# A change to a kernel

A Trainium2 kernel in raw Bass. Each change is traced through the code before it is run; then its result is given, and at the end why.

## The inputs

From the reference program:

~~~python
kernel_name = 'mk_adaln_d2_jaxref_r4_bd8e20'
~~~

The reference program's inputs, by name, type and shape:

~~~text
L0_attn_x: float32 [4, 1024, 256]
L0_attn_Wq: float32 [256, 256]
L0_attn_bq: float32 [256]
L0_attn_Wk: float32 [256, 256]
L0_attn_bk: float32 [256]
L0_attn_Wv: float32 [256, 256]
L0_attn_bv: float32 [256]
L0_attn_Wbeta: float32 [16, 256]
L0_attn_bbeta: float32 [16]
L0_attn_Wo: float32 [256, 256]
L0_attn_bo: float32 [256]
L0_attn_wq_conv: float32 [256, 4]
L0_attn_bq_conv: float32 [256]
L0_attn_wk_conv: float32 [256, 4]
L0_attn_bk_conv: float32 [256]
L0_attn_wv_conv: float32 [256, 4]
L0_attn_bv_conv: float32 [256]
L0_attn_norm_w: float32 [16]
L0_ffn_router_w: float32 [256, 16]
L0_ffn_wg_r: float32 [16, 256, 64]
L0_ffn_wu_r: float32 [16, 256, 64]
L0_ffn_wd_r: float32 [16, 64, 256]
L0_ffn_wg_s: float32 [2, 256, 128]
L0_ffn_wu_s: float32 [2, 256, 128]
L0_ffn_wd_s: float32 [2, 128, 256]
L0_c: float32 [4, 256]
L0_wmod: float32 [256, 1536]
L1_attn_W_in: float32 [256, 256]
L1_attn_b_in: float32 [256]
L1_attn_W_qkva: float32 [2048, 256]
L1_attn_b_qkva: float32 [2048]
L1_attn_W_y: float32 [256, 512]
L1_attn_b_y: float32 [256]
L1_attn_W_out: float32 [256, 256]
L1_attn_b_out: float32 [256]
L1_attn_h0_re: float32 [8, 32, 32]
L1_attn_h0_im: float32 [8, 32, 32]
L1_ffn_uzman_embeddings: float32 [8, 256]
L1_ffn_W1: float32 [8, 256, 1024]
L1_ffn_b1: float32 [8, 1024]
L1_ffn_W2: float32 [8, 1024, 256]
L1_ffn_b2: float32 [8, 256]
L1_ffn_onbellek_durumu: float32 [8]
L1_c: float32 [4, 256]
L1_wmod: float32 [256, 1536]
~~~

## The kernel

This version passes the check below. Parts that the changes do not touch are left out, as marked.

~~~python
import itertools
from contextlib import ExitStack
import numpy as np
import concourse.bass as bass
from concourse import mybir
F32 = mybir.dt.float32
I32 = mybir.dt.int32
U32 = mybir.dt.uint32
ALU = mybir.AluOpType
ACT = mybir.ActivationFunctionType
AX = mybir.AxisListType
P = 128
B, L, D = 4, 1024, 256
KC = D // P
SEG = 128
NSEG = L // SEG
NT = B * SEG
H0, HD0, TAPS = 16, 16, 4
PAST = TAPS - 1
HC = P // HD0
# ... lines 21 to 26 left out
HG = 2
# ... lines 28 to 44 left out
EXPERT_LOADS = [(w, e, half) for e in range(E1) for w in range(2) for half in range(2)]
LOADS = EXPERT_AT + len(EXPERT_LOADS)
CH = 32
ARENA = 22544
NCH = SEG // CH
# ... lines 50 to 55 left out
    at = 0
# ... lines 57 to 64 left out
    at = 0
# ... lines 66 to 73 left out
class Signal:
    def __init__(self, handle, rest, nxt, pre):
        self.handle, self.rest, self.nxt, self.pre, self.count = handle, rest, nxt, pre, 0
    def base(self, seg):
        return self.rest * max(seg, 0) + self.nxt * min(max(seg + 1, 0), NSEG) + self.pre * min(max(seg - PRE, 0), NSEG)
def build(nc, ins, out):
    with ExitStack() as ctx:
# ... lines 81 to 98 left out
        before = sb("before", [P, P])
# ... lines 100 to 132 left out
        H3 = sb("H3", [P, HG, B, 3, HD1])
# ... lines 134 to 146 left out
        arena = sb("arena", [P, ARENA])
        def carve(offset, shape):
            n = int(np.prod(shape[1:]))
            flat = arena[0:shape[0], offset:offset + n]
            assert offset + n <= ARENA, (offset, n)
            names = "abcdef"[:len(shape) - 1]
            view = flat if len(shape) == 2 else flat.rearrange(
                f"p ({' '.join(names)}) -> p {' '.join(names)}",
                **{k: v for k, v in zip(names, shape[1:])})
            return view, offset + n
        X_next, _ = carve(9216, [P, B, D])
        hT_next, _ = carve(10240, [P, KC, B, SEG])
        PX, _ = carve(13312, [P, KC, B, PAST + SEG])
        KpT, _ = carve(13312, [P, KC, B, SEG])
        Kc, _ = carve(14360, [P, KC, B, SEG])
        Vc, _ = carve(15384, [P, KC, B, SEG])
        sq, _ = carve(16408, [P, 2, KC, B, SEG])
        EXP, _ = carve(0, [P, 4, KC, B, SEG])
        Q_next, _ = carve(0, [P, KC, B, SEG])
        XX, _ = carve(4096, [P, 2, NCH, H0, HD0])
        WT, _ = carve(6144, [P, KC, NCH, SEG])
        Zc, _ = carve(7168, [P, KC, NCH, P])
        S_add, _ = carve(8192, [P, KC, B, P])
        On, _ = carve(9216, [P, KC, B, HC, HD0])
        oT, _ = carve(11264, [P, KC, B, SEG])
        Osq, _ = carve(18456, [P, KC, B, HC, HD0])
        q_norm, _ = carve(20088, [P, KC, B, HC])
        Nsub, _ = carve(14000, [P, 2, CH, CH])
        sub_prod, _ = carve(16048, [P, 2, CH * CH])
        Usub, _ = carve(20480, [P, 2, CH, CH])
        o = 0
        hid0, o = carve(o, [P, TILES0, B, SEG])
        sg0, o = carve(o, [P, 2, B, SEG])
        combT, o = carve(o, [E0, B, SEG])
        lg, o = carve(o, [P, 12, B, E0])
        sm, o = carve(o, [P, 16, B])
        o = 0
        V3, o = carve(o, [P, B, H1, 3, HD1])
        y2T, o = carve(o, [P, 4, B, SEG])
        uT = y2T[:, 0:KC]
        Q3a, o = carve(o, [P, 3, B, SEG])
        Q3b, o = carve(o, [P, 3, B, SEG])
        K2a, o = carve(o, [P, 2, B, SEG])
        TTa, o = carve(o, [P, 2, NT])
        TTb, o = carve(o, [P, 2, NT])
        wide_T, o = carve(o, [P, 2, NT])
        y3T = Q3a[:, 0:KC]
        Q3s, TTs = (Q3a, Q3b), (TTa, TTb)
        y2_flat = y2T[:, :, :, :].rearrange("p k b t -> p (k b t)")
        wides = (wide_T, y2_flat[:, 0:2 * NT].rearrange("p (r t) -> p r t", r=2))
        totals, _ = carve(22528, [P, HG, 2, B])
        def level_table(hg, lev):
            n = NT >> lev
            if lev == LEVELS:
                return totals[:, hg]
            return TTs[hg] if lev == 0 else wides[hg][:, :, NT - 2 * n:NT - n]
        K2s = (K2a, xn[:, :, :].rearrange("p b d -> p (b d)").rearrange("p (r b t) -> p r b t", r=2, b=B))
# ... lines 204 to 209 stand in the diff
        score_pairs = ([score[:, 2 * i:2 * i + 2] for i in range(2)],
                       [ring[:, 3 * i:3 * i + 2, :].rearrange("p h (b r t) -> p h b r t", b=B, r=2) for i in range(2)])
        nears = [v.rearrange("p (h b r t) -> p h b r t", h=HP, b=B, r=2)
                 for v in (h_tok[:, :, :].rearrange("p b d -> p (b d)"), y2_flat[:, 2 * NT:4 * NT])]
        Hx, o = carve(o, [P, B, 2, HP, 2 * HD1])
        KTs = [k2[:, :, :, :].rearrange("p r b t -> p (r b t)").rearrange("p (b r c) -> p b r c", b=B, r=2) for k2 in K2s]
        sqh, _ = carve(12288, [P, KC, B, SEG])
        rt, o = carve(19480, [P, 16, B, E1])
        rs, o = carve(o, [P, 24, B])
        o = 0
        w1, o = carve(o, [P, 2, 2, SLOT])
        w2, o = carve(o, [P, 2, 2, SLOT])
        b1, o = carve(o, [P, 2, HT1])
        b2, o = carve(o, [P, 2, D])
        h_rows, o = carve(o, [P, 2, 2, D])
        h_cols, o = carve(o, [P, 2, KC, T1])
        hid1, o = carve(o, [P, 2, HT1, T1])
        y_rows, o = carve(o, [P, 2, 2, D])
        plan, o = carve(o, [P, 8, TILES1 * E1])
        zeros, o = carve(o, [P, 2, D])
        x_of, o = carve(o, [P, 3, B, D])
        o = 0
        y_of, o = carve(o, [P, 3, 2, B, D])
        mixed, o = carve(o, [P, 3, B, D])
        bank = [ctx.enter_context(nc.psum_tensor(f"bank{i}", [P, 512], F32)) for i in range(8)]
        signals = []
        def signal(name, rest=0, nxt=0, pre=0):
            s = Signal(ctx.enter_context(nc.semaphore(name)), rest, nxt, pre)
            signals.append(s)
            return s
        tables_in = signal("tables_in")
        silu_done = signal("silu_done")
        mod_cols = signal("mod_cols")
        mod_rows = signal("mod_rows")
        mod_rows_taken = signal("mod_rows_taken")
        emb_sq = signal("emb_sq")
        emb_sum = signal("emb_sum")
        emb_root = signal("emb_root")
        started = signal("started")
        seg_open = signal("seg_open")
        x_in = signal("x_in", rest=16)
        x_next_in = signal("x_next_in", pre=16)
        x_out = signal("x_out", rest=16)
        ring_in = [signal(f"ring_in{i}", rest=16 * len(range(i, EXPERT_AT, SLOTS))) for i in range(SLOTS)]
        h_out = signal("h_out", rest=16 * 2 * B)
        n_out = signal("n_out", nxt=16)
        n_in = signal("n_in", nxt=32)
        u_out = signal("u_out", nxt=16)
        u_in = signal("u_in", nxt=64)
        dve_step = signal("dve_step", rest=198, nxt=13, pre=36)
        pre_var = signal("pre_var", pre=1)
        pre_rows = signal("pre_rows", pre=1)
        rank_read = signal("rank_read", rest=1)
# ... lines 263 to 268 left out
        sub_ok = signal("sub_ok", nxt=1)
        sub_mul = signal("sub_mul", nxt=62)
# ... lines 271 to 284 left out
        a_ok = signal("a_ok", rest=16)
# ... lines 286 to 292 left out
        pos_ok = signal("pos_ok", rest=1)
# ... lines 294 to 318 left out
        scored = signal("scored", rest=16)
# ... lines 320 to 357 left out
        zeroed = signal("zeroed", rest=6)
        k_ready = signal("k_ready", rest=14)
        key_part = signal("key_part", rest=28)
# ... lines 361 to 379 left out
        def up(s, who=None):
            s.count += 1
            if who is not None:
                last[who] = s
            return s.handle, 1
# ... lines 385 to 387 left out
        def counted(seg, mine):
            for s in mine:
                assert s.count == s.base(seg + 1)
        def turns(turn):
            for seg in range(PRE, NSEG):
                turn(seg, seg >= 0, -1 <= seg < NSEG - 1, seg + 2 < NSEG)
# ... lines 394 to 410 left out
        def _(sp):
# ... lines 412 to 420 left out
            for g in range(HG):
                for b in range(B):
                    sp.dma_start(H3[:, g, b, 1:3], ins["h0"][:, g]).then_inc(tables_in.handle, 16)
            def turn(seg, rest, nxt, pre):
                def at(s, k):
                    return s.handle, s.base(seg) + k
                if seg == PRE:
                    sp.wait_ge(started.handle, 4)
                    sp.sem_inc(seg_open.handle, 1)
                def load_next():
                    sp.dma_start(X_next, x_seg[seg + 2:seg + 3].rearrange("a p b d -> (a p) b d")).then_inc(*up16(x_next_in))
                if pre and not rest:
                    if nxt:
                        sp.wait_ge(pre_tr.handle, pre_tr.base(seg - 1) + KC)
# ... lines 435 to 451 left out
                if rest:
                    here = x_seg[seg:seg + 1]
                    sp.wait_ge(x_out.handle, x_out.base(seg))
                    if seg > 0:
                        sp.wait_ge(xn_ok.handle, xn_ok.base(seg - 1) + 3)
# ... lines 457 to 459 left out
                if nxt:
# ... lines 461 to 464 left out
                    for half in range(2):
                        src = n_d[2 * half:2 * half + 2].rearrange("c s g t -> g (c s) t")
                        sp.dma_start(Nsub[64 * half:64 * half + 64].rearrange("p c s t -> p (c s) t"), src)\
# ... lines 468 to 480 left out
                if pre and rest:
                    sp.wait_ge(*at(k_ready, 1))
                    sp.wait_ge(*at(q_ready, 2 * HG + 1))
                    load_next()
                if rest:
                    sp.wait_ge(*at(x_done, 6))
                    sp.dma_start(x_d[seg:seg + 1].rearrange("a p b d -> (a p) b d"), X[:, :, :]).then_inc(*up16(x_out))
                counted(seg, [x_in, x_next_in, x_out, n_out, n_in, u_out, u_in, *ring_in])
# ... lines 489 to 547 left out
        def _(act):
            me = "act"
            NTAB = 16 * (len(TABLES) + 6 + HG * B)
# ... lines 551 to 557 left out
            def turn(seg, rest, nxt, pre):
                def at(s, k):
                    return s.handle, s.base(seg) + k
                def settle():
                    s = last[me]
                    act.wait_ge(s.handle, s.count)
                if seg == PRE:
# ... lines 565 to 637 left out
                if rest:
# ... lines 639 to 655 left out
                    for hg in range(HG):
                        Q3, K2, TT = Q3s[hg], K2s[hg], TTs[hg]
                        for c in range(6):
                            n = hg * 6 + c
                            act.wait_ge(*at(plane_mm, n + 1))
                            dst = TT[:, c, 0:NT] if c < 2 \
# ... lines 662 to 683 left out
                    def lay_middle(hg):
                        act.wait_ge(*at(scored, 2 * (INNER + 1) + hg + 1))
# ... lines 686 to 692 left out
                    def lay_far(hg):
                        act.wait_ge(*at(scored, 2 * LEVELS + hg + 1))
# ... lines 695 to 709 left out
                    act.wait_ge(*at(zeroed, 2))
                    fill_state(0)
                    act.wait_ge(*at(zeroed, 6))
                    for hg in range(HG):
                        lay_near(hg)
                    for hg in range(HG):
                        lay_middle(hg)
                    for hg in range(HG):
                        lay_far(hg)
                    act.wait_ge(*at(k_ready, HG * LEVELS))
                    act.wait_ge(*at(q_ready, HG * (STEPS + 1)))
# ... lines 721 to 802 left out
                counted(seg, [pre_root, pre_hT, k_root, q_root, ln_root, hT_ok, px_ok, beta_ok, root, sq_ok, par_ok, k_tok_ok, v_tok_ok,
# ... lines 804 to 807 left out
            for i in range(TILES1):
                for pair in range(HT1 // 2):
# ... lines 810 to 812 left out
                    for half in range(2):
                        t = 2 * pair + half
                        ins_ = act.activation(hid1[:, i % 2, t], bank[pair][:, half * T1:(half + 1) * T1], ACT.Gelu,
# ... lines 816 to 818 left out
        def _(dve):
            me = "dve"
            NTAB = 16 * (len(TABLES) + 6 + HG * B)
# ... lines 822 to 879 left out
            def turn(seg, rest, nxt, pre):
                def at(s, k):
                    return s.handle, s.base(seg) + k
                def settle():
                    s = last[me]
                    dve.wait_ge(s.handle, s.count)
                def step(ins_):
                    ins_.then_inc(*up(dve_step, me))
                    settle()
                def norm_sums(rows_, ready):
                    if me in last:
                        settle()
# ... lines 892 to 898 left out
                def norm_rows(rows_, out_, done):
                    step(dve.reciprocal(ln_rstd[:, :], ln_std[:, :]))
                    for b in range(B):
                        ins_ = dve.tensor_scalar(out_[:, b, :], rows_[:, b, :], ln_mv[:, b, 0:1], ln_rstd[:, b:b + 1],
                                                 ALU.subtract, ALU.mult)
# ... lines 904 to 913 left out
                def residual(n, banks, blk, which, bias):
                    for j in range(2):
                        two = slice(2 * j, 2 * j + 2)
                        dve.wait_ge(*at(res, 2 * n + j + 1))
                        y = bank[banks[j]][:, :].rearrange("p (b d) -> p b d", b=2)
                        g = gates[:, blk, which, two]
                        if bias is None:
                            step(dve.tensor_tensor(xn[:, two], y, g, ALU.mult))
                        else:
                            step(dve.tensor_tensor(xn[:, two], y, row(bias).unsqueeze(1).to_broadcast([P, 2, D]),
                                                   ALU.add))
                            step(dve.tensor_tensor(xn[:, two], xn[:, two], g, ALU.mult))
                        dve.tensor_tensor(X[:, two], X[:, two], xn[:, two], ALU.add).then_inc(*up(x_done, me))
                if seg == PRE:
# ... lines 928 to 930 left out
                def substitute(first, end):
                    for t in range(first, end):
                        for c in range(2):
                            part = sub_prod[:, c, 0:t * t].rearrange("p (j s) -> p j s", s=t)
                            dve.wait_ge(*at(sub_mul, 2 * (t - 1) + c + 1))
                            dve.tensor_reduce(Usub[:, c, 0:t, t], part, AX.X, ALU.add).then_inc(*up(sub_sum, me))
                    settle()
                def chunk_rows(c):
                    q = slice(CH * c, CH * c + CH)
                    for k in range(KC):
                        dve.wait_ge(*at(ws_mm, KC * c + k + 1))
                        dve.tensor_tensor(Zc[q, k].rearrange("p j (h e) -> p j h e", e=HD0),
                                          XX[q, 0, :, k * HC:(k + 1) * HC],
                                          bank[6 + k][q, :].rearrange("p (j h e) -> p j h e", j=NCH, e=HD0), ALU.subtract)\
# ... lines 945 to 951 left out
                def conv(i, first, end):
# ... lines 953 to 958 left out
                    else:
                        settle()
# ... lines 961 to 973 left out
                    if end == TAPS:
                        settle()
# ... lines 976 to 1034 left out
                if rest:
# ... lines 1036 to 1062 left out
                    dve.tensor_tensor(lg[:, 0], logits, wide(sm[:, 0], E0), ALU.subtract).then_inc(*up(logit_sub, me))
# ... lines 1064 to 1107 left out
                    def take_scores(hg, k):
# ... lines 1109 to 1113 left out
                        for h in range(HP):
                            if k == 0:
                                dst = near_score[:, h].rearrange("p b r (n m) -> p (b r) n m", m=m)
                            else:
                                dst = near_score[:, h].rearrange("p b r (n two m) -> p (b r) n two m", two=2, m=m)[:, :, :, 1]
# ... lines 1119 to 1122 left out
                    def state_step(hg):
                        total = level_table(hg, LEVELS)
                        dve.wait_ge(*at(r_mm, hg + 1))
                        settle()
# ... lines 1127 to 1136 left out
                        dve.tensor_scalar(H3[:, hg, :, 0], H3[:, hg, :, 2], -1.0, None, ALU.mult)\
                           .then_inc(*up(state_ok, me))
                    for hg in range(HG):
                        Q3, TT = Q3s[hg], TTs[hg]
                        a2 = TT[:, :, 0:NT]
                        dve.wait_ge(*at(plane_ok, 6 * hg + 2))
                        settle()
                        step(dve.tensor_tensor(t1[:, :, :], a2, a2, ALU.mult))
                        dve.tensor_tensor(t1[:, 0], t1[:, 0], t1[:, 1], ALU.add).then_inc(*up(mag_ok, me))
                        dve.wait_ge(*at(plane_ok, 6 * hg + 4))
                        dve.tensor_scalar(Q3[:, 0], Q3[:, 2], -1.0, None, ALU.mult).then_inc(*up(q_ready, me))
                        settle()
                        step(dve.tensor_scalar(t1[:, 1], t1[:, 0], 1.0, None, ALU.add))
                        step(dve.reciprocal(t1[:, 1], t1[:, 1]))
                        if hg == 0:
                            values()
                        dve.wait_ge(*at(mag_root, hg + 1))
                        step(dve.tensor_tensor(t1[:, 0], t2[:, 0], t1[:, 1], ALU.mult))
                        dve.tensor_tensor(a2, a2, twice(t1[:, 0]), ALU.mult).then_inc(*up(a_ok, me))
                        settle()
                    for hg in range(HG):
                        Q3, TT = Q3s[hg], TTs[hg]
                        q2 = Q3[:, 1:3].rearrange(flat)
                        step(dve.tensor_tensor(t1[:, :, :], q2, twice(TT[:, 0, 0:NT]), ALU.mult))
                        step(dve.tensor_tensor(t2[:, :, :], Q3[:, 0:2].rearrange(flat), twice(TT[:, 1, 0:NT]), ALU.mult))
                        dve.wait_ge(*at(scored, hg + 1))
                        step(dve.tensor_tensor(q2, t1[:, :, :], t2[:, :, :], ALU.add))
                        dve.tensor_scalar(Q3[:, 0], Q3[:, 2], -1.0, None, ALU.mult).then_inc(*up(q_ready, me))
                        dve.wait_ge(*at(zeroed, 3))
                        take_scores(hg, 0)
                        settle()
                    for lev, hg in itertools.product(range(LEVELS), range(HG)):
                        Q3 = Q3s[hg]
                        m = 1 << lev
                        nb = SEG // (2 * m)
                        n = NT >> lev
                        w = level_table(hg, lev).rearrange("p r (j two) -> p r j two", two=2)
                        wider = level_table(hg, lev + 1)
                        ta, tb = t1[:, :, 256:256 + n // 2], t2[:, :, 256:256 + n // 2]
                        half = "p r b (n two m) -> p r (b n) two m"
                        Tb = w[:, :, :, 0]
                        def over(v):
                            return v.unsqueeze(1).unsqueeze(3).to_broadcast([P, 2, B * nb, m])
                        def tmp(t):
                            return t[:, :, 0:NT // 2].rearrange("p r (n m) -> p r n m", m=m)
                        q_hi = Q3[:, 1:3].rearrange(half, two=2, m=m)[:, :, :, 1]
                        q_lo = Q3[:, 0:2].rearrange(half, two=2, m=m)[:, :, :, 1]
                        dve.tensor_tensor(tmp(t1), q_hi, over(Tb[:, 0]), ALU.mult).then_inc(*up(dve_step, me))
                        dve.tensor_tensor(tmp(t2), q_lo, over(Tb[:, 1]), ALU.mult).then_inc(*up(dve_step, me))
                        dve.tensor_tensor(ta, w[:, :, :, 0], twice(w[:, 0, :, 1]), ALU.mult).then_inc(*up(dve_step, me))
                        step(dve.tensor_tensor(tb, w[:, :, :, 0], twice(w[:, 1, :, 1]), ALU.mult))
                        dve.tensor_tensor(wider[:, 0], ta[:, 0], tb[:, 1], ALU.subtract)
                        dve.tensor_tensor(wider[:, 1], ta[:, 1], tb[:, 0], ALU.add).then_inc(*up(a_ok, me))
                        settle()
# ... lines 1191 to 1196 stand in the diff
                    if pre:
                        next_norm()
                    for hg in range(HG):
                        state_step(hg)
                    residual(2, (0, 1), 1, 0, "b_out")
                    layer_norm(2)
                elif nxt:
                    next_norm()
                    dve.wait_ge(*at(n_in, n_in.nxt))
                    substitute(1, CH)
                    dve.sem_inc(*up(sub_ok))
                elif pre:
                    next_norm()
                if pre:
                    conv(0, 0, TAPS)
                if rest:
                    dve.wait_ge(*at(hT_ok, 3))
                    dve.tensor_tensor(sqh[:, :, :, :], hT[:, :, :, :], hT[:, :, :, :], ALU.mult).then_inc(*up(hsq_ok, me))
                if pre:
                    conv(1, 0, 2)
                if nxt:
                    chunk_rows(0)
                if pre:
                    conv(1, 2, 3)
                if nxt:
                    chunk_state(0)
                if pre:
                    conv(1, 3, TAPS)
                if nxt:
                    chunk_rows(1)
                    chunk_state(1)
                    chunk_rows(2)
                if pre:
                    conv(2, 0, 1)
                if nxt:
                    chunk_state(2)
                if rest:
                    sim = rt[:, 0]
                    dve.wait_ge(*at(router, 2))
                    dve.tensor_copy(rs[:, 0], bank[0][:, 32:36]).then_inc(*up(rt_var, me))
                    step(dve.tensor_copy(sim, bank[0][:, 0:B * E1].rearrange("p (b e) -> p b e", b=B)))
                if pre:
                    conv(2, 1, 2)
                if nxt:
                    chunk_rows(3)
                if pre:
                    conv(2, 2, 3)
                if nxt:
                    chunk_state(3)
                if pre:
                    conv(2, 3, TAPS)
                if rest:
                    step(dve.tensor_scalar(rt[:, 1], sim, -1.0, None, ALU.mult))
                    pick(rs[:, 2], rt[:, 2], rt[:, 1], None, const("up8"), rt[:, 3], rt[:, 4], rs[:, 3])
                    dve.wait_ge(*at(rt_root, 1))
                    step(dve.tensor_scalar(rs[:, 4], rs[:, 1], 1e-8, None, ALU.add))
                    step(dve.reciprocal(rs[:, 5], rs[:, 4]))
                    step(dve.tensor_tensor(rt[:, 5], sim, emb_rnorm[:, :].unsqueeze(1).to_broadcast([P, B, E1]), ALU.mult))
                    step(dve.tensor_tensor(rt[:, 5], rt[:, 5], wide(rs[:, 5], E1), ALU.mult))
                    step(dve.tensor_scalar(rt[:, 6], row("cache").unsqueeze(1).to_broadcast([P, B, E1]), 0.1, None,
                                           ALU.mult))
                    step(dve.tensor_tensor(rt[:, 5], rt[:, 5], rt[:, 6], ALU.add))
                    def flat2(v):
                        return v.rearrange("p b e -> p (b e)")
                    step(dve.scalar_tensor_tensor(flat2(rt[:, 5]), flat2(rt[:, 2]), -1e30, flat2(rt[:, 5]),
                                                  ALU.mult, ALU.add))
                    pick(rs[:, 6], rt[:, 7], rt[:, 5], sim, const("rev8"), rt[:, 3], rt[:, 4], rs[:, 3])
                    step(dve.scalar_tensor_tensor(flat2(rt[:, 8]), flat2(rt[:, 7]), -1e30, flat2(rt[:, 5]),
                                                  ALU.mult, ALU.add))
                    pick(rs[:, 7], rt[:, 9], rt[:, 8], sim, const("rev8"), rt[:, 3], rt[:, 4], rs[:, 3])
                    step(dve.tensor_tensor(rt[:, 11], rt[:, 7], rt[:, 9], ALU.add))
                    dve.sem_inc(*up(hot_ok))
                    dve.tensor_tensor(rs[:, 10], rs[:, 7], rs[:, 6], ALU.subtract).then_inc(*up(rt_gap, me))
                if pre:
                    scaled_keys()
                if nxt:
                    delta_out()
                if rest:
                    dve.wait_ge(*at(rank_mm, 1))
                    ranks = rt[:, 14:16].rearrange("p a b e -> p (a b e)")[:, 0:(B + 1) * E1]
                    settle()
                    dve.tensor_copy(ranks, bank[1][:, 0:(B + 1) * E1]).then_inc(*up(rank_read, me))
                    settle()
                    step(dve.tensor_tensor(rt[:, 12], ranks[:, 0:B * E1].rearrange("p (b e) -> p b e", b=B),
                                           next_row[:, :].unsqueeze(1).to_broadcast([P, B, E1]), ALU.add))
                    step(dve.tensor_tensor(rt[:, 13], rt[:, 12], rt[:, 7], ALU.mult))
                    step(dve.tensor_reduce(rs[:, 15], rt[:, 13], AX.X, ALU.add))
                    step(dve.tensor_tensor(rt[:, 13], rt[:, 12], rt[:, 9], ALU.mult))
                    step(dve.tensor_reduce(rs[:, 16], rt[:, 13], AX.X, ALU.add))
                    pos = rs[:, 15:17]
                    dve.tensor_copy(pos_now[:, :], pos.rearrange("p k b -> p (k b)")).then_inc(*up(pos_ok, me))
                    this = slice(seg, seg + 1)
                    step(dve.tensor_copy(where[:, this].rearrange("p s k b -> p (s k b)"), pos.rearrange("p k b -> p (k b)")))
                    dve.wait_ge(*at(rt_exp, 1))
                    step(dve.tensor_scalar(rs[:, 12], rs[:, 11], 1.0, None, ALU.add))
                    step(dve.reciprocal(rs[:, 13], rs[:, 12]))
                    step(dve.tensor_tensor(rs[:, 14], rs[:, 11], rs[:, 13], ALU.mult))
                    step(dve.tensor_copy(share[:, this].rearrange("p s k b -> p (s k b)"),
                                         rs[:, 13:15].rearrange("p k b -> p (k b)")))
                    step(dve.tensor_tensor(next_row[:, :], next_row[:, :], ranks[:, B * E1:], ALU.add))
                if pre:
                    query_norms()
                settle()
# ... lines 1300 to 1306 stand in the diff
            def plan_step(ins_):
                planned[0] += 1
                ins_.then_inc(dve_step.handle, 1)
                dve.wait_ge(dve_step.handle, dve_step.base(NSEG) + planned[0])
            dve.wait_ge(started.handle, 4 * (NSEG - PRE) + 4)
            plan_step(dve.memset(zeros, 0.0))
            nums = plan[:, 0].rearrange("p (a i) -> p a i", i=TILES1)
            count, tiles, end = plan[:, 1, 0:E1], plan[:, 1, E1:2 * E1], plan[:, 1, 2 * E1:3 * E1]
            wide = plan[:, 2]
            expert, first, dummy, local, safe, h_row = [nums[:, a] for a in range(6)]
            shift, jump = plan[:, 1, 3 * E1:4 * E1], plan[:, 1, 4 * E1:5 * E1]
            plan_step(dve.tensor_tensor(count, next_row[:, :], region[:, :], ALU.subtract))
            over = wide[:, 0:E1 * 16].rearrange("p (e j) -> p e j", e=E1)
            plan_step(dve.tensor_tensor(over, count.unsqueeze(2).to_broadcast([P, E1, 16]),
                                        step16[:, :].unsqueeze(1).to_broadcast([P, E1, 16]), ALU.is_gt))
            plan_step(dve.tensor_reduce(tiles, over, AX.X, ALU.add))
            upto = wide[:, 0:E1 * E1].rearrange("p (e f) -> p e f", e=E1)
            ends = plan[:, 5, 0:E1 * E1].rearrange("p (e f) -> p e f", e=E1)
            plan_step(dve.tensor_tensor(ends, tile_no[:, 0:E1].unsqueeze(1).to_broadcast([P, E1, E1]),
                                        tile_no[:, 0:E1].unsqueeze(2).to_broadcast([P, E1, E1]), ALU.is_le))
            plan_step(dve.tensor_tensor(upto, ends,
                                        tiles.unsqueeze(1).to_broadcast([P, E1, E1]), ALU.mult))
            plan_step(dve.tensor_reduce(end, upto, AX.X, ALU.add))
            done_ = wide.rearrange("p (i e) -> p i e", e=E1)
            plan_step(dve.tensor_tensor(done_, tile_no[:, :].unsqueeze(2).to_broadcast([P, TILES1, E1]),
                                        end.unsqueeze(1).to_broadcast([P, TILES1, E1]), ALU.is_ge))
            plan_step(dve.tensor_reduce(expert, done_, AX.X, ALU.add))
            plan_step(dve.tensor_tensor(done_, done_, tiles.unsqueeze(1).to_broadcast([P, TILES1, E1]), ALU.mult))
            plan_step(dve.tensor_reduce(first, done_, AX.X, ALU.add))
            plan_step(dve.tensor_scalar(dummy, expert, float(E1), None, ALU.is_ge))
            plan_step(dve.tensor_tensor(local, tile_no[:, :], first, ALU.subtract))
            plan_step(dve.scalar_tensor_tensor(local, dummy, 1.0, local, ALU.is_lt, ALU.mult))
            plan_step(dve.tensor_scalar(h_row, expert, float(REGION), None, ALU.mult))
            plan_step(dve.scalar_tensor_tensor(h_row, local, float(T1), h_row, ALU.mult, ALU.add))
            plan_step(dve.tensor_scalar(safe, expert, float(E1 - 1), None, ALU.min))
            plan_step(dve.tensor_copy(plan_i[0:1, 0], safe[0:1]))
            plan_step(dve.tensor_copy(plan_i[0:1, 1], h_row[0:1]))
            dve.tensor_copy(pad_i[0:1, :], next_row[0:1, :]).then_inc(*up(plan_ok))
            plan_step(dve.tensor_tensor(shift, end, tiles, ALU.subtract))
            plan_step(dve.scalar_tensor_tensor(shift, shift, float(T1), region[:, :], ALU.mult, ALU.subtract))
            plan_step(dve.tensor_tensor(jump[:, 1:], shift[:, 1:], shift[:, 0:E1 - 1], ALU.subtract))
            spots = where[:, :, :, :].rearrange("p s k b -> p (s k b)")
            moved, part = plan[:, 3, 0:NSEG * 2 * B], plan[:, 4, 0:NSEG * 2 * B]
            plan_step(dve.tensor_copy(moved, spots))
            for e in range(1, E1):
                plan_step(dve.tensor_scalar(part, spots, float(REGION * e), jump[:, e:e + 1], ALU.is_ge, ALU.mult))
                plan_step(dve.tensor_tensor(moved, moved, part, ALU.add))
            dve.tensor_copy(y_at[:, :, :, :].rearrange("p s k b -> p (s k b)"), moved).then_inc(*up(spots_ok))
            def columns(i):
                dve.wait_ge(turned.handle, i + 1)
                if i >= 2:
                    dve.wait_ge(h1_mm.handle, 4 * (i - 1))
                dve.tensor_copy(h_cols[:, i % 2].rearrange("p k t -> p (k t)"), bank[6 + i % 2][:, :]).then_inc(*up(cols_ok))
            for i in range(2):
# ... lines 1361 to 1370 left out
                dve.wait_ge(y_back[s % 3].handle, 16 * 2 * B * (s // 3 + 1))
                if s >= 3:
                    dve.wait_ge(mixed_out[s % 3].handle, 16 * (s // 3))
                m = mixed[:, s % 3]
                for b in range(B):
                    ins_ = dve.tensor_scalar(m[:, b], y_of[:, s % 3, 0, b], share[:, s, 0, b:b + 1], None, ALU.mult)
                plan_step(ins_)
                for b in range(B):
                    ins_ = dve.scalar_tensor_tensor(m[:, b], y_of[:, s % 3, 1, b], share[:, s, 1, b:b + 1], m[:, b],
                                                    ALU.mult, ALU.add)
                plan_step(ins_)
                plan_step(dve.tensor_tensor(m, m, gates[:, 1, 1], ALU.mult))
                dve.wait_ge(x_back[s % 3].handle, 16 * (s // 3 + 1))
                dve.tensor_tensor(m, m, x_of[:, s % 3], ALU.add).then_inc(*up(mixed_ok))
        @block.gpsimd
        def _(pool):
            me = "pool"
            pool.iota(apart, [[1, P]], base=0, channel_multiplier=-1).then_inc(numbered.handle, 1)
            pool.iota(counting, [[1, TILES1]], base=0, channel_multiplier=0).then_inc(numbered.handle, 1)
            for c in range(NCH):
                pool.wait_ge(numbered.handle, 2 + c)
                pool.iota(near[CH * c:CH * c + CH, :], [[1, CH]], base=0, channel_multiplier=-1).then_inc(numbered.handle, 1)
            pool.sem_inc(started.handle, 1)
            def turn(seg, rest, nxt, pre):
                def at(s, k):
                    return s.handle, s.base(seg) + k
                def settle():
                    s = last[me]
                    pool.wait_ge(s.handle, s.count)
                if nxt:
                    pool.wait_ge(*at(n_in, n_in.nxt))
                    for t in range(1, CH):
                        for c in range(2):
                            if t > 1:
                                pool.wait_ge(*at(sub_sum, 2 * (t - 2) + c + 1))
                            part = sub_prod[:, c, 0:t * t].rearrange("p (j s) -> p j s", s=t)
                            pool.tensor_tensor(part, Usub[:, c, 0:t, 0:t],
                                               Nsub[:, c, t, 0:t].unsqueeze(1).to_broadcast([P, t, t]), ALU.mult)\
                                .then_inc(*up(sub_mul, me))
                if rest:
                    pool.wait_ge(*(at(sub_ok, 1) if nxt else at(ln_var_ok, 2)))
                    pool.memset(nears[0].rearrange("p h b r t -> p (h b r t)"), 0.0).then_inc(*up(zeroed, me))
                    pool.memset(Hx[:, :, :, :, :].rearrange("p b r h j -> p (b r h j)"), 0.0).then_inc(*up(zeroed, me))
                    for near_score in nears[1:]:
                        pool.memset(near_score.rearrange("p h b r t -> p (h b r t)"), 0.0).then_inc(*up(zeroed, me))
                    pool.memset(score[:, :, :, :, :].rearrange("p h b r t -> p (h b r t)"), 0.0).then_inc(*up(zeroed, me))
                    pool.wait_ge(*at(plane_mm, 6 * HG))
                    pool.wait_ge(*at(v_mm, B))
                    for pair in score_pairs[1]:
                        pool.memset(pair.rearrange("p h b r t -> p h (b r t)"), 0.0).then_inc(*up(zeroed, me))
                    def turn_key_columns(hg, lev):
                        m = 1 << lev
                        w = level_table(hg, lev).rearrange("p r (j two) -> p r j two", two=2)
                        later = w[:, :, :, 1]
# ... lines 1425 to 1443 stand in the diff
                    pool.wait_ge(*at(h_tok_ok, 2))
                    pool.wait_ge(*at(pos_ok, 1))
                    for k in range(2):
                        for b in range(B):
                            spot = bass.IndirectOffsetOnAxis(ap=pos_now[:, k * B + b:k * B + b + 1], axis=0)
                            pool.indirect_dma_start(out=h_d, out_offset=spot, in_=h_tok[:, b, :], in_offset=None)\
                                .then_inc(h_out.handle, 16)
                    pool.wait_ge(h_out.handle, h_out.base(seg + 1))
                else:
# ... lines 1453 to 1459 stand in the diff
            for s in range(2):
                pool.wait_ge(y_out[s].handle, 16 * len(range(s, TILES1, 2)))
            for s in range(NSEG):
                if s >= 3:
                    pool.wait_ge(mixed_ok.handle, s - 2)
                for k in range(2):
                    for b in range(B):
                        spot = bass.IndirectOffsetOnAxis(ap=y_at[:, s, k, b:b + 1], axis=0)
                        pool.indirect_dma_start(out=y_of[:, s % 3, k, b], out_offset=None, in_=y_d, in_offset=spot)\
                            .then_inc(*up16(y_back[s % 3]))
        @block.tensor
        def _(pe):
            NTAB = 16 * (len(TABLES) + 6 + HG * B)
            mm = pe.matmul
            pe.wait_ge(tables_in.handle, NTAB)
            pe.wait_ge(emb_sq.handle, 2)
            esq = arena[:, 4096:4096 + KC * E1].rearrange("p (k e) -> p k e", k=KC)
            for k in range(KC):
                i_ = mm(bank[1][:, 0:E1], const("ones"), esq[:, k], start=(k == 0), stop=(k == KC - 1))
            i_.then_inc(emb_sum.handle, 1)
            for blk in range(2):
                for w, src in enumerate((0, 1, 3, 4)):
                    for kc in range(KC):
                        at_ = ((blk * 4 + w) * KC + kc) * B
                        for k in range(KC):
                            i_ = mm(bank[0][:, at_:at_ + B], wmod[blk][:, k, src * D + kc * P:src * D + kc * P + P],
                                    silu_c[:, blk, k, :], start=(k == 0), stop=(k == KC - 1))
            i_.then_inc(mod_cols.handle, 1)
            pe.wait_ge(mod_cols.handle, 2)
            c_wide = arena[:, 0:2 * KC * B * P].rearrange("p (a k b j) -> p a k b j", a=2, k=KC, b=B)
            for i in range(8):
                blk, g = i // 4, (i // 2) % 2
                for j in range(2):
                    b = 2 * (i % 2) + j
                    for k in range(KC):
                        src = (2 + 3 * g) * D
                        i_ = mm(bank[i][:, j * D:(j + 1) * D], c_wide[:, blk, k, b], wmod[blk][:, k, src:src + D],
                                start=(k == 0), stop=(k == KC - 1))
                i_.then_inc(mod_rows.handle, 1)
            pe.sem_inc(started.handle, 1)
            def turn(seg, rest, nxt, pre):
                def at(s, k):
                    return s.handle, s.base(seg) + k
                def rhs(t, k):
                    return t[:, k].rearrange("p b t -> p (b t)")
                def was(s, k):
                    return s.handle, s.base(seg - 1) + k
                def turn_rows(n, base=0):
                    pe.wait_ge(*at(xn_ok, n + 1))
                    for k in range(KC):
                        for b in range(B):
                            i_ = pe.transpose(bank[base + k][:, b * SEG:(b + 1) * SEG], xn[:, b, k * P:(k + 1) * P], ident)
                    i_.then_inc(*up(ln_tr))
# ... lines 1513 to 1649 left out
                if seg == PRE:
                    pe.wait_ge(seg_open.handle, 1)
                if rest:
                    pe.wait_ge(*was(ot_ok, KC))
                    tokens((0, 1), oT, w_o, was(rank_read, 1) if seg else None)
# ... lines 1655 to 1669 left out
                if rest:
# ... lines 1671 to 1724 left out
                    for n in range(6 * HG):
# ... lines 1726 to 1736 left out
                    def level(hg, k):
                        Q3, K2 = Q3s[hg], K2s[hg]
                        lev = k - 1
                        if k == 0:
                            pe.wait_ge(*at(plane_ok, 6 * HG))
                            if hg:
                                pe.wait_ge(*at(v3_ok, B))
                        else:
                            if lev:
                                pe.wait_ge(*at(k_ready, 2 * lev + hg - 1))
                            if lev <= INNER:
                                pe.wait_ge(*at(masked, HP * (2 * lev + hg + 1)))
# ... lines 1749 to 1751 left out
                        for b in range(B):
                            for r in range(2):
                                for x in range(HP * NCH if lev < INNER else 2 * HP if lev == INNER else HP):
# ... lines 1755 to 1757 left out
                                    if lev < INNER:
# ... lines 1759 to 1761 left out
                                        if k:
                                            q = q.rearrange("p r (n two m) -> p r n two m", two=2, m=1 << lev)[:, :, :, 1]
                                        width = 2 * BLK if k == 0 else BLK
                                    elif lev == INNER:
# ... lines 1766 to 1775 left out
                        i_.then_inc(*up(scored))
                    def outputs(hg):
# ... lines 1778 to 1780 left out
                        pe.wait_ge(*at(laid, HG + hg + 1))
# ... lines 1782 to 1795 left out
                    def turn_keys(hg):
                        K2 = K2s[hg]
                        pe.wait_ge(*at(k_ready, 2 * (LEVELS - 1) + hg + 1))
                        pe.wait_ge(*at(laid, HG + hg + 1))
# ... lines 1800 to 1815 left out
                    for k in range(STEPS):
                        for hg in range(HG):
# ... lines 1818 to 1836 left out
                if nxt:
                    pe.wait_ge(*at(u_in, u_in.nxt))
                    pe.wait_ge(*was(v_tok_ok, 2))
                    if rest:
                        pe.wait_ge(*at(state_ok, HG))
                        pe.wait_ge(*at(y2_ok, 2 * HG))
                        pe.wait_ge(*at(kt_ok, HG * B))
# ... lines 1844 to 1940 left out
                counted(seg, [pre_tr, ln_tr, proj, beta_mm, k_tok_mm, v_tok_mm, kpT_mm, gram_mm, tx_mm, wt_mm, ws_mm, su_mm, az_mm, ot_mm, nrm, res, router, comb_tr, gate_mm, up_mm, down0_used, u_mm, plane_mm, v_mm,
                            scored, y_mm, kt_mm, r_mm, y3_mm, h_tok_mm, rank_mm])
# ... lines 1943 to 1986 left out
def constants():
# ... lines 1988 to 2000 left out
    for lev in range(LEVELS):
        m = 1 << lev
# ... lines 2003 to 2009 left out
def kernel(**inputs):
# ... lines 2011 to 2017 left out
    def planes(w):
        v = w.reshape(HG, P, 4, 2, *w.shape[1:])
        return np.stack([v[g, :, c, r] for g in range(HG) for c in (3, 0, 1) for r in range(2)])
# ... lines 2021 to 2030 left out
    h0 = np.stack([a["L1_attn_h0_re"], a["L1_attn_h0_im"]], 2).reshape(HG, P, 2, HD1).transpose(1, 0, 2, 3)
# ... lines 2032 to 2042 left out
    for w, e, half in EXPERT_LOADS:
        if w:
            loads.append(chunks(a["L1_ffn_W2"][e])[:, 4 * half:4 * half + 4].reshape(P, -1))
        else:
            loads.append(chunks(a["L1_ffn_W1"][e])[:, :, 512 * half:512 * half + 512].reshape(P, -1))
# ... lines 2048 to 2072 left out
~~~

## The check

Each version is built for the chip and then run in the instruction-level simulator with its race detector on. The run must end, and the outputs must be finite and agree with the reference within bounds. A version can fail by a data race, a semaphore race, a deadlock, NaN or inf, wrong values, a read of memory that it has not written, or a refusal by the build. The simulator fills memory that was never written with NaN and refuses most reads of bytes that still belong to an earlier tile. The race detector takes semaphore waits and drains, with what follows from them, as order. Queue order serves between TensorE's matmuls and transposes, except in the row-tile case below; on another engine it does not order a compute instruction's write after an earlier compute instruction's read, whatever the distance. It also counts as data races, when nothing orders them, two engines on one PSUM bank and 32-partition quadrant, reads included; two matmuls from different row tiles of one tiling mode into one bank and quadrant; and two Pool instructions in which different Q7 cores both read or both write the same 16 partitions, the cores being counted from each operand's start partition. A wait on an engine's compute instruction covers its earlier compute instructions. Most reads of SBUF or PSUM bytes last written under another tensor's name are refused, padding included.

## Change 1, to the kernel above

~~~diff
--- before.py
+++ after.py
@@ -204,6 +204,9 @@
         t1, o = carve(o, [P, 2, NT])
         t2, o = carve(o, [P, 2, NT])
         u1, u2 = [hT[:, k].rearrange("p b t -> p (b t)").rearrange("p (r t) -> p r t", r=2) for k in range(KC)]
+        u3, _ = carve(20480, [P, 2, NT])
+        u4, _ = carve(21504, [P, 2, NT])
+        us = ((u1, u2), (u3, u4))
         score, o = carve(o, [P, HP, B, 2, SEG])
         scores = ([score[:, h] for h in range(HP)],
                   [ring[:, i, :].rearrange("p (b r t) -> p b r t", b=B, r=2) for i in (0, 1, 3, 4)])
@@ -1191,6 +1194,10 @@
                         dve.wait_ge(*at(scored, 2 * (lev + 1) + hg + 1))
                         step(dve.tensor_tensor(q_hi, tmp(t1), tmp(t2), ALU.add))
                         dve.tensor_scalar(q_lo[:, 0], q_hi[:, 1], -1.0, None, ALU.mult).then_inc(*up(q_ready, me))
+                        kk = K2s[hg][:, :, :, :].rearrange(half, two=2, m=m)[:, :, :, 0]
+                        dve.wait_ge(*at(key_part, 2 * (HG * lev + hg + 1)))
+                        dve.tensor_tensor(kk[:, 0], tmp(us[hg][0])[:, 0], tmp(us[hg][1])[:, 1], ALU.subtract)
+                        dve.tensor_tensor(kk[:, 1], tmp(us[hg][0])[:, 1], tmp(us[hg][1])[:, 0], ALU.add).then_inc(*up(k_ready, me))
                         if lev < INNER:
                             take_scores(hg, lev + 1)
                         settle()
@@ -1300,7 +1307,7 @@
                 counted(seg, [pre_var, pre_rows, rank_read, dve_step, ln_var_ok, xn_ok, px_free, conv_ok, kp_ok, na_ok, sub_ok, sub_sum, z_ok, s_ok, o_var, on_ok,
                              logit_sub, comb_ok, comb_copied, hid0_ok, x_done, mag_ok, v3_ok, a_ok,
                              q_ready, masked, state_ok, hsq_ok, rt_var, rt_gap, hot_ok,
-                             pos_ok])
+                             pos_ok, k_ready])
                 dve.sem_inc(started.handle, 1)
             turns(turn)
             planned = [0]
@@ -1425,19 +1432,15 @@
                         kk = K2s[hg][:, :, :, :].rearrange("p r b (n two m) -> p r (b n) two m", two=2, m=m)[:, :, :, 0]
                         def over(v):
                             return v.unsqueeze(1).unsqueeze(3).to_broadcast([P, 2, NT // (2 * m), m])
-                        v1, v2 = [u[:, :, 0:NT // 2].rearrange("p r (n m) -> p r n m", m=m) for u in (u1, u2)]
+                        v1, v2 = [u[:, :, 0:NT // 2].rearrange("p r (n m) -> p r n m", m=m) for u in us[hg]]
                         if lev == 0:
                             pool.wait_ge(*at(plane_ok, 6 * hg + 6))
                             pool.wait_ge(*at(a_ok, hg + 1))
                         else:
                             pool.wait_ge(*at(a_ok, 2 * lev + hg + 1))
-                        settle()
+                            pool.wait_ge(*at(k_ready, 2 * lev + hg - 1))
                         pool.tensor_tensor(v1, kk, over(later[:, 0]), ALU.mult).then_inc(*up(key_part, me))
                         pool.tensor_tensor(v2, kk, over(later[:, 1]), ALU.mult).then_inc(*up(key_part, me))
-                        settle()
-                        pool.wait_ge(*at(scored, 2 * (lev + 1) + hg + 1))
-                        pool.tensor_tensor(kk[:, 0], v1[:, 0], v2[:, 1], ALU.subtract)
-                        pool.tensor_tensor(kk[:, 1], v1[:, 1], v2[:, 0], ALU.add).then_inc(*up(k_ready, me))
                     for lev, hg in itertools.product(range(LEVELS), range(HG)):
                         turn_key_columns(hg, lev)
                     settle()
@@ -1453,7 +1456,7 @@
                     pool.wait_ge(seg_open.handle, 1)
                 if me in last:
                     settle()
-                counted(seg, [zeroed, sub_mul, key_part, k_ready])
+                counted(seg, [zeroed, sub_mul, key_part])
                 pool.sem_inc(started.handle, 1)
             turns(turn)
             pool.wait_ge(spots_ok.handle, 1)
~~~

### Trace

**Step 1, the hunks.**
- Hunk 1 carves `u3` at 20480 and `u4` at 21504, each `[P, 2, NT]`, and sets `us = ((u1, u2), (u3, u4))`.
- Hunk 2 gives DVE the final subtract and add on `kk`. It waits on `key_part`, increments `k_ready`, and reads `us[hg]`.
- Hunk 3 adds `k_ready` to DVE's `counted` list.
- Hunk 4 makes Pool write its products into `us[hg]`. It drops two `settle()` calls, the `scored` wait and the combining pair, and adds a `k_ready` wait for lev > 0.
- Hunk 5 removes `k_ready` from Pool's list.

**Step 2, sizes and bounds.** NT = 4*128 = 512. The score pairs give HP = 4. H1 = 8 and HD1 = 32 are inferred from D = 256 and HG = 2. The carve then runs as follows:
- V3 0..3072, y2T ..5120, Q3a ..6656, Q3b ..8192
- K2a ..9216, TTa ..10240, TTb ..11264, wide_T ..12288
- t1 ..13312, t2 ..14336, score (4096) ..18432, Hx (4*2*4*64 = 2048) ..20480

`u3` takes 20480..21504 and `u4` takes 21504..22528. `totals` takes 22528..22544, which equals ARENA. The new buffers fit exactly and miss Hx, `rt` and `totals`. The allocation itself does not grow.

**Step 3, shapes and operands.** `u1` is `hT[:, k]` viewed as r = 2, t = 256. `tmp` takes 0:256 of it and of `u3`, giving `[P, 2, 256/m, m]`. `kk` uses the `half` string over `[P, 2, B, SEG]`, giving `[P, 2, 4*nb, m]` with 4*nb = 256/m. The shapes agree at m = 1, 8 and 64. All operands are fp32 in SBUF, all on the same partitions, so DVE may take them.

**Step 4, can the waits deadlock?** LEVELS is 7, since `k_ready` has rest=14 and HG = 2.
- Trip (0,0): Pool waits `plane_ok` 6 and `a_ok` 1, then raises `key_part` to 2. DVE waits 2*(0+0+1) = 2 and raises `k_ready` to 1.
- Trip (0,1): `key_part` reaches 4, DVE waits 4, and `k_ready` becomes 2.
- Trip (1,0): Pool waits `a_ok` 3, which DVE raises in its (0,0) trip, and `k_ready` 1. `key_part` becomes 6 and DVE waits 6.
- Trip (3,1): Pool waits `a_ok` 8 and `k_ready` 6. DVE waits `key_part` 16.
- Trip (6,1): Pool waits `a_ok` 14 and `k_ready` 12. DVE waits `key_part` 28, the declared rest value, and `k_ready` ends at 14.

Every DVE `key_part` wait needs Pool work whose own `a_ok` and `k_ready` waits were met by earlier DVE increments. PE's level k waits `k_ready` 2*lev+hg-1, which is also raised earlier. No cycle appears.

**Step 5, is `kk` overwritten while still read?** PE reads K2 for the scores. DVE has already waited `scored` at 2*(lev+1)+hg+1, the value Pool used before. Pool's reads of `kk` are covered by `key_part`. The two DVE writes are disjoint planes, and the increment on the second covers the first for PE. Pool's next read of the same head group waits 2*lev+hg-1, exactly the value raised by trip (lev-1, hg).

**Step 6, the removed settles.** Pool's v1 and v2 are distinct. Reuse of `us[hg]` one level later must follow DVE's reads and Pool's own writes. DVE waited for those writes through `key_part`, and its reads precede the `k_ready` that Pool waits on, so cross-core hazards on Pool close too. The trip's `settle()` covers the combine before the next trip.

**Step 7, external users of `k_ready`.** SP waits `k_ready` 1 before loading X_next over TTa (9216..10240). That value now implies `key_part` 2, so Pool's level-0 read of TTa is finished. ACT's wait at 14 implies `key_part` 28. Nothing is lost. Only DVE increments the semaphore, so no semaphore race arises there.

**Step 8, who else holds 20480..22528?** `Usub, _ = carve(20480, [P, 2, CH, CH])` is 2*32*32 = 2048 columns, exactly the `u3`+`u4` range. Before the change no other printed segment carve reached it. `q_norm` ends at 20152 and Hx at 20480.

The products actually written are 20480..20736 and 20992..21248 for `u3`, and 21504..21760 and 22016..22272 for `u4`. In `Usub[:, 0]` these are rows 0..7 and 16..23, diagonals included, and likewise for `Usub[:, 1]`.

**Step 9, does the substitution itself rebuild those bytes?** In the printed code DVE writes only `Usub[:, c, 0:t, t]` for t = 1..31, the strict upper part. Pool reads `Usub[:, c, 0:t, 0:t]`.
- At t = 1 it reads element (0,0), which no reduce ever writes, after only `n_in`.
- At t = 2 it reads (0,0), (0,1), (1,0) and (1,1), of which only (0,1) was reduced.
- At t = 31 it reads the whole 31 by 31 square, diagonal and lower triangle included.

So diagonal and lower triangle must be preset. Pool's turn is printed whole and presets nothing. The preset lies in omitted lines, either once (DVE has three unseen lines under `if seg == PRE:`) or per segment. Nothing printed restores it after the key columns. A range held by `Usub` alone fits a preset made once.

**Step 10, following that by segment.** Seg -1 has no rest, so its substitution is clean. In seg 0 Pool substitutes first, then waits `sub_ok`, and at (0,1) writes key products into `Usub` rows 0..7 and 16..23. In seg 1, Pool at t = 1 multiplies N by `u3[0]`, a key product, instead of the preset value. The reduced columns inherit it, `Usub` goes out as the triangular factor, and the delta state for seg 2 and later is wrong though finite. Only an unseen per-segment preset would stop this.

**Step 11, the store of `Usub`.** SP sends `Usub` out under `u_out`. Neither Pool nor DVE waits on `u_out` or `u_in` in the printed lines before `u3` is written; from `sub_ok` on, Pool's waits there are `sub_ok`, `plane_mm`, `v_mm`, `plane_ok` and `a_ok`. An order could still come from SP's omitted weight loads, if they follow its `u_out` wait and feed `plane_mm`. Those lines are left out, so a race is possible but not established.

**Step 12, weighing.** The handshake, shapes and counts hold. The fault is the overlap of `u3` and `u4` with `Usub`, whose diagonal and lower triangle no printed line rewrites. Wrong finite values from seg 1's substitution on rank first. A race between the `u_out` read and Pool's write ranks second. The version would pass only if omitted lines both preset `Usub` every segment and order the store.

Verdict before the run: it gives wrong values (chance of passing: 30 in 100).

### Result

The version failed with a data race.

~~~text
RaceCondition: Single-core race (core 0)
WRITE(arena) without proper synchronization with prior op READ(arena) that updates u_out to 32, but this WRITE only waited on u_out >= 16. The prior op is SDMA packets on HWDGE queue of SP (qSPDynamicHW) engines 0,1,2,3,4,5,6,7,8,9,10,11,12,13,14,15 (#50 on engine 0).
Prior Instruction I-121 :  SP DMACopy wait:S[sub_ok]>=2 out=[dt.float32@u_d_set:[[2048, 128], [1, 2048]]] in=[dt.float32@arena_set+20480:[[22544, 128], [1, 2048]]] queue=qSPDynamicHW mode=Copy oob_is_err=True cce_op=AluOpType.bypass single_packet=False ant_dge_precooked=True  update:S[u_out]+=16
Current Instruction I-14792 :  PL TensorTensor wait:S[a_ok]>=2 out=[dt.float32@arena_set+20480:[[22544, 128], [512, 2], [1, 256]]] in=[dt.float32@xn_set:[[1024, 128], [2, 512]], dt.float32@arena_set+10241:[[22544, 128], [0, 2], [2, 256]]] op=AluOpType.mult  update:S[key_part]++1
~~~

## Trying a fix

Step 11 found it: prior I-121 is SP's `Usub` store, raising `u_out` to 32; current I-14792 is Pool's `u3` write, ordered only after 16. Step 8's overlap also threatens `Usub`'s likely preset, so leaving that range mends more than waiting.

~~~diff
--- before.py
+++ after.py
@@ -205,7 +205,5 @@
         t2, o = carve(o, [P, 2, NT])
         u1, u2 = [hT[:, k].rearrange("p b t -> p (b t)").rearrange("p (r t) -> p r t", r=2) for k in range(KC)]
-        u3, _ = carve(20480, [P, 2, NT])
-        u4, _ = carve(21504, [P, 2, NT])
-        us = ((u1, u2), (u3, u4))
+        us = ((u1, u2), (u1, u2))
         score, o = carve(o, [P, HP, B, 2, SEG])
         scores = ([score[:, h] for h in range(HP)],
@@ -1439,5 +1437,5 @@
                         else:
                             pool.wait_ge(*at(a_ok, 2 * lev + hg + 1))
-                            pool.wait_ge(*at(k_ready, 2 * lev + hg - 1))
+                        pool.wait_ge(*at(k_ready, 2 * lev + hg))
                         pool.tensor_tensor(v1, kk, over(later[:, 0]), ALU.mult).then_inc(*up(key_part, me))
                         pool.tensor_tensor(v2, kk, over(later[:, 1]), ALU.mult).then_inc(*up(key_part, me))
~~~

`Usub` keeps its columns, and the combine stays on DVE. Both head groups share `u1` and `u2`, so Pool's trip n waits for `k_ready` n, after DVE's last read of them. Trip (0,1) now waits 1, which needs `scored` 3, as the old Pool combine did; no cycle follows. No space is added. The remaining risk is a later fault, in unprinted lines, that the first race hid. Chance of passing: 85 in 100.

The patched version passed the check.

The pass confirms that, with `u3` and `u4` gone, the shared `u1` and `u2` suffice under the `k_ready` waits; it was not run on a chip. The patch cures the fault. It gives up the separate buffers of the second head group: each Pool trip after the first now waits for DVE's previous combine. The combine stays on DVE. Whether `Usub` is preset once or per segment remains a guess at left-out lines, untested by either run.

## Why change 1 failed

The deciding rule is the message's, and the Trainium skill on DMA ordering agrees: only the full completion count says a DMA is finished. A wait that lets the store start does not free its source. Before the change both head groups' products went into `hT`, so no key product reached the stored columns. The hazard exists on a chip; whether the store would still be reading so much later is not run.

The trace in hindsight. Step 11 had the reported pair but left it as "a race is possible but not established", supposing that weight loads behind `u_out` might feed `plane_mm`. Step 12 then ranked wrong values first.

The printed code leaned towards the race. The printed waiter on the Usub round trip is PE's `pe.wait_ge(*at(u_in, u_in.nxt))`, in the `if nxt:` block that stands after the loop `for n in range(6 * HG):` in the same turn, so that wait does not order the plane matmuls of the turn after the store. Pool's waits that step 11 lists show no store completion. The detector refutes the supposed chain.

Steps 9 and 10 rest wrong values on a preset made once. The reads of the diagonal and lower triangle are printed, the preset is not, and the failing run stopped at the race, so this second fault is not shown. The patched version writes no key products into Usub, so its pass does not settle the question. The address sums in steps 2 and 8 and the semaphore counts in step 4 hold.

To carry over. When a change puts new scratch over a buffer that a DMA stores out, look for a wait on that store's completion count that orders the writer, its own or one that reaches it through other engines' waits; a wait that only allows the store to start, such as `sub_ok` here, does not protect its source.
